# A change to a kernel

A Trainium2 kernel in raw Bass. Each change is traced through the code before it is run; then its result is given, and at the end why.

## The inputs

From the reference program:

~~~python
kernel_name = 'mk_recurrent_d1_jaxref_r4_aa4fe6'
_drawn_inputs = setup_inputs
def setup_inputs(seed: int=0):
    np.random.seed(seed)
    _w = jnp.asarray
    def _L0_attn_setup():
        import jax, jax.numpy as jnp
        import numpy as np
        D_MODEL = 512
        N_HEADS = 16
        SEQ_LEN = 512
        BATCH = 2
        BIAS_MAX = 8.0
        def alibi_bias(n_heads, seq_len, dtype):
            pos = jnp.arange(1 - seq_len, 1, dtype=dtype)
            m = jnp.arange(1, n_heads + 1, dtype=dtype) * (BIAS_MAX / n_heads)
            slopes = 1.0 / 2.0 ** m
            return pos[None, :] * slopes[:, None]
        key = jax.random.key(seed)
        k1, k2, k3 = jax.random.split(key, 3)
        s = 1.0 / np.sqrt(D_MODEL)
        x = jax.random.normal(k1, (BATCH, SEQ_LEN, D_MODEL), dtype=jnp.float32)
        Wqkv = jax.random.normal(k2, (3 * D_MODEL, D_MODEL), dtype=jnp.float32) * s
        b_qkv = jnp.zeros((3 * D_MODEL,), dtype=jnp.float32)
        Wout = jax.random.normal(k3, (D_MODEL, D_MODEL), dtype=jnp.float32) * s
        b_out = jnp.zeros((D_MODEL,), dtype=jnp.float32)
        return {'x': x, 'Wqkv': Wqkv, 'b_qkv': b_qkv, 'Wout': Wout, 'b_out': b_out}
    _L0_attn_in = _L0_attn_setup()
    def _L0_ffn_setup():
        import jax, jax.numpy as jnp
        import numpy as np
        DIM = 512
        HIDDEN = 2048
        NUM_EXPERTS = 2
        BATCH, SEQ = (4, 256)
        key = jax.random.key(seed)
        k1, k2, k3, k4 = jax.random.split(key, 4)
        x = jax.random.normal(k1, (BATCH, SEQ, DIM), dtype=jnp.float32)
        w_router = jax.random.normal(k2, (NUM_EXPERTS, DIM), dtype=jnp.float32) * (1.0 / np.sqrt(DIM))
        w_fc = jax.random.normal(k3, (NUM_EXPERTS, HIDDEN, DIM), dtype=jnp.float32) * (1.0 / np.sqrt(DIM))
        w_proj = jax.random.normal(k4, (NUM_EXPERTS, DIM, HIDDEN), dtype=jnp.float32) * (1.0 / np.sqrt(HIDDEN))
        return {'x': x, 'w_router': w_router, 'w_fc': w_fc, 'w_proj': w_proj}
    _L0_ffn_in = _L0_ffn_setup()
    _d = {'L0_attn_x': _L0_attn_in['x'], 'L0_attn_Wqkv': _L0_attn_in['Wqkv'], 'L0_attn_b_qkv': _L0_attn_in['b_qkv'], 'L0_attn_Wout': _L0_attn_in['Wout'], 'L0_attn_b_out': _L0_attn_in['b_out'], 'L0_ffn_w_router': _L0_ffn_in['w_router'], 'L0_ffn_w_fc': _L0_ffn_in['w_fc'], 'L0_ffn_w_proj': _L0_ffn_in['w_proj']}
    _x0 = _d['L0_attn_x']
    _d['L0_attn_x'] = jax.random.normal(jax.random.fold_in(jax.random.key(seed), 1), (8, 512, 512), dtype=_x0.dtype)
    del _x0
    return _d
def setup_inputs(seed=0):
    import zlib
    import numpy as np
    out = dict(_drawn_inputs(seed))
    spreads = {'L0_attn_b_qkv': (0.0, 0.1), 'L0_attn_b_out': (0.0, 0.1)}
    factors = {}
    for name, (base, spread) in spreads.items():
        noise = np.random.default_rng([zlib.crc32(name.encode()), seed]).standard_normal(out[name].shape)
        drawn = base * np.exp(spread * noise) if base else spread * noise
        out[name] = jnp.asarray(drawn.astype(out[name].dtype))
    for name, factor in factors.items():
        out[name] = (out[name] * factor).astype(out[name].dtype)
    return out
~~~

## The kernel

This version passes the check below. Parts that the changes do not touch are left out, as marked.

~~~python
import concourse.bass as bass
from concourse import mybir
from concourse.alu_op_type import AluOpType as ALU
from contextlib import ExitStack
import numpy as np
P = 128
B, S, D = 8, 512, 512
H, HD = 16, 32
TOK = B * S
KC = D // P
QB = S // P
HG = P // HD
NG = H // HG
NU = B * NG
E, HID = 2, 2048
HC = HID // 512
TT = 256
SLOTS = TOK // TT + 1
# ... lines 19 to 25 left out
F32, F16, I32 = mybir.dt.float32, mybir.dt.float16, mybir.dt.int32
# ... lines 27 to 30 left out
C_N = C_SLOT + SLOTS
(X_SWQ, X_RPM, X_SWO, X_SWR, X_PA, X_PM, X_PAO, X_PAR, X_CK, X_CC, X_CS, X_CR, X_T0, X_T1,
 X_S1, X_S2, X_CY, X_PA1, X_PA2, X_N) = range(20)
def constants():
# ... lines 35 to 41 left out
    slope = 2.0 ** (-(np.arange(H) + 1) * 8.0 / H)
# ... lines 43 to 46 left out
    c[:, C_NSL:C_NSL + H] = -slope[None, :]
    c[:, C_SLOT:C_SLOT + SLOTS] = TT * np.arange(SLOTS)[None, :] + P
    return c
def wait(eng, sem, value, apart=None):
    if isinstance(value, int) and value <= 0:
        return
    eng.wait_ge(sem, value)
    if apart is not None and not isinstance(value, int):
        eng.sem_inc(apart, 1)
def within(n, lo, hi):
    return not isinstance(n, int) or lo <= n < hi
def batches(eng, iteration):
    for b in range(-1, B + 1):
        iteration(b, b % 2)
WEIGHTS = ["q", "k", "logits", "v", "o"]
JOBS = [("q", 0, 2), ("ctx", -1, 3), ("k", 0, 2), ("q", 0, 3), ("k", 0, 3),
        ("o", -1, 0), ("x", 1, 0), ("ctx", 0, 0), ("o", -1, 1), ("x", 1, 1),
        ("x", 1, 2), ("o", -1, 2), ("o", -1, 3), ("x", 1, 3),
        ("q", 1, 0), ("ctx", 0, 1), ("k", 1, 0), ("logits", 1, 0), ("v", 1, 0),
        ("v", 1, 1), ("q", 1, 1), ("ctx", 0, 2), ("k", 1, 1), ("rank", 1, 0),
        ("v", 1, 2), ("v", 1, 3)]
# ... lines 68 to 74 stand in the diff
S_LEAD, M_LEAD, E_LEAD, N_LEAD = 4, 3, 2, 1
def job_exists(b, pos):
    return not isinstance(b, int) or 0 <= b + JOBS[pos][1] < B
def head_at(b, n):
    return (b, n) if 0 <= n < H else ((b + 1, n - H) if n >= H else (b - 1, n + H))
def attention_block(nc, ctx, io, sc, conf, esum, mall, eslot, eint, tint, ebase):
    with ExitStack() as mem:
        sb = lambda n, s, d: mem.enter_context(nc.sbuf_tensor(n, s, d))
        wqkv = sb("wqkv", [P, KC, 2, 3 * D], F16)
        pt = sb("pt", [P, 2, HG, CAUSAL], F32)
        pr = sb("pr", [P, HG, CAUSAL], F32)
        v = sb("v", [P, 2, QB, D], F32)
        qs = sb("qs", [P, 2, HG, S], F16)
        ks = sb("ks", [P, 2, HG, S], F16)
        cx = sb("cx", [P, NG, 2, S], F16)
# ... lines 90 to 93 left out
        xT = sb("xT", [P, 2, 2, KC, S], F16)
        stage = sb("stage", [P, 2, S], F32)
        pre = sb("pre", [P, 2, 2, S], F16)
        base = sb("base", [P, S], F32)
        so = sb("so", [P, QB, D], F32)
        wst = sb("wst", [P, 2048], F32)
        wout = sb("wout", [P, NG, 2, D], F16)
        wr = sb("wr", [P, KC, 2, E], F16)
# ... lines 102 to 105 left out
        nsl = sb("nsl", [P, H], F32)
        lt16 = sb("lt16", [P, P], F16)
        ones16 = sb("ones16", [P, P], F16)
# ... lines 109 to 112 left out
        tf = sb("tf", [P, SLOTS], F32)
# ... lines 114 to 129 left out
        e16 = sb("e16", [P, QB + 1], F16)
        epre = sb("epre", [P, QB + 1], F16)
# ... lines 132 to 142 left out
    names = ("const_in w_in wr_in bout_in largest absmax allmax scales biases w_split_hi w_split_lo setup "
             "ln_stats rstd_ready xn_ready xT_done xT_hi xT_lo V_done V_out "
             "qk_done qk_staged qk_hi qk_lo S_done ttr_done exp_done rden_done norm_done "
             "T_done T_act T_dve PV_done ctx_staged ctx_hi ctx_lo O_done O_evac "
             "R_done R_part R2_done logits_read rank_read e_ready nd_ready rexp_done meta_ready m_in wmax_in wmax_done "
             "apart_dve apart_sp apart_pool dve_link wm_link pool_link meta_out routed scaled "
# ... lines 149 to 176 left out
    def jobs(b, odd, step, kinds=("q", "k", "v", "x", "o", "logits", "rank")):
# ... lines 178 to 181 left out
    def att_sync(sp, ffn):
# ... lines 183 to 212 left out
        def iteration(b, odd):
# ... lines 214 to 231 left out
            if b == B:
                ffn["sync"](sp, range(0, 6))
# ... lines 234 to 246 left out
        ffn["sync"](sp, range(6, ffn["pieces"]))
        for i in range(QB):
            sp.wait_ge(s_out[i], 16 * (B + 1))
    def att_tensor(pe, ffn):
# ... lines 251 to 317 left out
        def scores(b, h):
            g, j = h // HG, h % HG
            par = g % 2
            n = (b * H + h) * QB
# ... lines 322 to 324 left out
            for i in range(QB):
                if i != 1:
                    wait(pe, s["ttr_done"], n - QB + max(i, 1) + 1)
# ... lines 328 to 330 left out
        def ptrans(b, g, j, r):
            if not within(b, 0, B):
                return
            h = b * H + g * HG + j
# ... lines 335 to 337 left out
            if r < 2:
                wait(pe, s["T_act"], h * 2 + r - 1)
            else:
                wait(pe, s["T_dve"], h)
# ... lines 342 to 349 left out
        def pv(b, g, par, psC):
            u = b * NG + g
            wait(pe, s["T_act"], (u + 1) * 8)
            wait(pe, s["T_dve"], (u + 1) * 4)
# ... lines 354 to 363 left out
        def iteration(b, odd):
            for step in range(H):
# ... lines 366 to 370 left out
                if not todo:
                    between()
                for n, p in enumerate(todo):
                    job(b, odd, p, between if n == 0 else lambda: None)
                ptrans(b, g, j, 2)
                hb, h = head_at(b, step + S_LEAD)
                if within(hb, 0, B):
                    scores(hb, h)
                for p in STEP[step]:
# ... lines 380 to 395 stand in the diff
        ffn["tensor"](pe)
    def att_scalar(act, ffn):
        def prepare():
            act.wait_ge(s["scales"], 1)
            for hi, _, src, c in weight_parts():
                nc.scalar.activation(hi, src, ACT.Copy, scale=sc[:, c:c + 1]).then_inc(s["w_split_hi"], 1)
            act.wait_ge(s["biases"], 1)
        def read_out(kind, b, i, par, ps):
            if kind in ("q", "k"):
# ... lines 405 to 407 left out
                nc.scalar.activation(stage[:, w, :], ps[:], ACT.Identity,
                                     bias=bqs[:, w * NG + i:w * NG + i + 1],
                                     scale=cq[:, i:i + 1] if w == 0 else sc[:, X_CK:X_CK + 1]
                                     ).then_inc(s["qk_staged"], 1)
            elif kind == "ctx":
# ... lines 413 to 415 left out
                nc.scalar.activation(cf[:], ps[:], ACT.Identity, bias=bqs[:, 2 * NG + i:2 * NG + i + 1],
                                     scale=sc[:, X_CC:X_CC + 1]).then_inc(s["ctx_staged"], 1)
            elif kind == "x":
# ... lines 419 to 423 left out
                nc.scalar.activation(xT[:, par, 0, :, i * P:(i + 1) * P],
                                     ps[:].rearrange("p (k n) -> p k n", k=KC),
                                     ACT.Copy, scale=1024.0).then_inc(s["xT_hi"], 1)
            elif kind == "v":
# ... lines 428 to 430 left out
                nc.scalar.activation(v[:, par, i, :], ps[:], ACT.Copy,
                                     scale=2.0 ** -19).then_inc(s["V_out"], 1)
        def iteration(b, odd):
            more = within(b, -1, B - 1)
            for step in range(H):
# ... lines 436 to 438 left out
                hd = b * H + step
                hb, h = head_at(b, step + E_LEAD)
                def turned(r):
# ... lines 442 to 449 left out
                    nc.scalar.activation(pt[:, g % 2, j, o:o + w], psT[r][:, 0:w], ACT.Copy
                                         ).then_inc(s["T_act"], 1)
                def exps(i):
# ... lines 453 to 455 left out
                    if i == 0:
                        wait(act, s["rden_done"], hb * H + h - HG + 1)
                    wait(act, s["ttr_done"], (hb * H + h) * QB + i + 1)
                    p_ = pr[:, h % HG, ROWOFF[i]:ROWOFF[i] + (i + 1) * P]
                    nc.scalar.activation(p_, p_, ACT.Exp, bias=mn[:, c:c + 1], scale=-1.0,
                                         accum_out=den[:, c:c + 1]).then_inc(s["exp_done"], 1)
                if j == 1:
                    for args in jobs(b, odd, step - 1, ("ctx",)):
                        read_out(*args)
                turned(0)
                exps(0)
                exps(1)
                turned(1)
                exps(2)
# ... lines 470 to 480 stand in the diff
        batches(act, iteration)
        ffn["scalar"](act)
    def att_vector(dve, ffn):
        n_setup = [0]
        def setup(ins):
            n_setup[0] += 1
            ins.then_inc(s["setup"], 1)
            dve.wait_ge(s["setup"], n_setup[0])
        nc.vector.memset(half[:], -0.5)
# ... lines 490 to 514 left out
        def prepare():
# ... lines 516 to 523 left out
            setup(ts(amr[:, 1:2], amr[:, 0:1], float(D), amr[:, 1:2], ALU.mult, ALU.add))
# ... lines 525 to 546 left out
            setup(ts(nsl[:], conf[:, C_NSL:C_NSL + H], x(X_T0), None, ALU.mult))
# ... lines 548 to 553 left out
        def route(part):
            LAST = SLOTS - 1
            if part == 0:
                setup(ts(n0[:, 0:1], esum[:, 0:1], -1.0, float(TOK), ALU.mult, ALU.add))
# ... lines 558 to 560 left out
            if part == 1:
                setup(ts(n0i[:, 0:1], n0i[:, 0:1], TOK - P, None, ALU.bitwise_and))
                setup(nc.vector.tensor_copy(n0[:, 1:3], n0i[:]))
                setup(ts(eslot[:], conf[:, C_SLOT:C_SLOT + SLOTS], n0[:, 0:1], None, ALU.is_gt))
                setup(ts(eslot[:, LAST:SLOTS], n0[:, 2:3], 1.0 / P, None, ALU.mult))
            if part == 2:
                setup(ts(n0[:, 3:4], n0[:, 1:2], -1.0, float(TOK - P), ALU.mult, ALU.add))
                setup(ts(tf[:], eslot[:], n0[:, 2:3], -1.0, ALU.mult, ALU.mult))
                setup(nc.vector.tensor_tensor(tf[:], tf[:], conf[:, C_SLOT:C_SLOT + SLOTS], ALU.add))
                setup(ts(tint[:], tf[:], 1.0 / P, -1.0, ALU.mult, ALU.add))
            if part == 3:
                setup(ts(tf[:, 0:1], eslot[:, LAST:SLOTS], n0[:, 3:4], n0[:, 1:2], ALU.mult, ALU.add))
                setup(ts(tint[:, LAST:SLOTS], tf[:, 0:1], 1.0 / P, None, ALU.mult))
                setup(ts(eint[:], eslot[:], eslot[:, 0:1], None, ALU.not_equal))
                setup(ts(ebase[:, 0:1], eslot[:, 0:1], 2.0 * HC, None, ALU.mult))
                ts(ebase[:, 1:2], eslot[:, 0:1], -2.0 * HC, 2.0 * HC, ALU.mult, ALU.add).then_inc(s["routed"], 1)
                dve.wait_ge(s["routed"], 1)
# ... lines 578 to 582 left out
        def weight_scales():
            dve.wait_ge(s["fam_spread"], 1)
            setup(ts(x(X_PA1, 2).bitcast(I32), psA[0][:, 0:2].bitcast(I32), 0x7F800000, None, ALU.bitwise_and))
            setup(nc.vector.reciprocal(x(X_S1, 2), x(X_PA1, 2)))
            setup(ts(x(X_S1, 2), x(X_S1, 2), 2.0 ** 14, None, ALU.mult))
            setup(nc.vector.tensor_tensor(x(X_CY), x(X_PA1), x(X_PA1), ALU.mult))
            setup(nc.vector.tensor_tensor(x(X_CY), x(X_CY), x(X_PA2), ALU.mult))
            ts(x(X_CY), x(X_CY), 2.0 ** -8, None, ALU.mult).then_inc(s["scaled"], 1)
        LINKS = 17
        def iteration(b, odd):
# ... lines 593 to 609 left out
            def read_out(kind, bj, i, pj, ps):
# ... lines 611 to 617 left out
                elif kind == "o":
                    wait(dve, s["O_done"], bj * QB + i + 2)
                    wait(dve, s_out[i], (bj + 1) * 16)
                    nc.vector.scalar_tensor_tensor(
                        out=so[:, i, :], in0=ps[:], scalar=x(X_CS),
                        in1=bout[:], op0=ALU.mult, op1=ALU.add).then_inc(s["O_evac"], 1)
# ... lines 624 to 632 left out
            def choose(psR):
# ... lines 634 to 644 left out
                for i in range(1, QB):
                    link(nc.vector.tensor_tensor(epre[:, i + 1:i + 2], epre[:, i:i + 1], ef[:, i:i + 1],
                                                 ALU.add))
                nc.vector.memset(t0[:, 0:1], 0.0).then_inc(s["e_ready"], 1)
            def place(psK):
# ... lines 650 to 652 left out
                nc.vector.tensor_scalar(rk[:], psK, esum[:, 0:1], None, ALU.add
# ... lines 654 to 657 left out
                link(ts(t1[:], tid[:], -1.0, float(TOK - 1), ALU.mult, ALU.add))
                link(nc.vector.tensor_tensor(t1[:], t1[:], ef[:, 0:QB], ALU.mult))
                link(nc.vector.tensor_tensor(t0[:], t0[:], t1[:], ALU.add))
                nc.vector.tensor_copy(pos[:], t0[:])
                nc.vector.tensor_copy(meta[:, :, 0], tid[:])
                link(ts(t1[:], ex[:], 1.0, None, ALU.add))
# ... lines 664 to 667 left out
                link(ts(tid[:], tid[:], float(S), None, ALU.add))
                nc.vector.memset(rk[:, 0:1], 0.0).then_inc(s["meta_ready"], 1)
            for step in range(H):
# ... lines 671 to 675 left out
                hd = b * H + step
                hb, h = head_at(b, step + M_LEAD)
                def turned(r):
# ... lines 679 to 686 left out
                    nc.vector.tensor_copy(pt[:, g % 2, j, o:o + w], psT[r][:, 0:w]
                                          ).then_inc(s["T_dve"], 1)
                def masked(i):
                    if not within(hb, 0, B):
                        return
                    if i == 0:
                        wait(dve, s["T_done"], (hb * H + h - HG + 1) * 3)
                    w = (i + 1) * P
                    c = (h % HG) * QB + i
                    wait(dve, s["S_done"], (hb * H + h) * QB + max(i, 1) + 1, s["apart_dve"])
                    nc.vector.tensor_tensor_reduce(
                        out=pr[:, h % HG, ROWOFF[i]:ROWOFF[i] + w], in0=rows[i],
                        in1=base[:, S - w:S], scale=nsl[:, h:h + 1], scalar=3e38,
                        op0=ALU.add, op1=ALU.min, accum_out=mn[:, c:c + 1]).then_inc(s["ttr_done"], 1)
                rb, rh = head_at(b, step + N_LEAD)
                if within(rb, 0, B):
                    wait(dve, s["exp_done"], (rb * H + rh + 1) * QB)
                    wait(dve, s["norm_done"], (rb * H + rh - HG + 1) * QB)
# ... lines 705 to 719 left out
                at = WMAX_AT if b < B - 1 else WMAX_LAST
# ... lines 721 to 726 left out
                    dve.wait_ge(s["wmax_done"], b * 4 + m + 1)
                    nc.vector.tensor_tensor(fam[:, c:c + 1], fam[:, c:c + 1], fam[:, 2:3], ALU.max
                                            ).then_inc(s["wm_link"], 1)
                    dve.wait_ge(s["wm_link"], b * 4 + m + 1)
                if j == (3 if g else 2):
                    pb, pg = (b, g - 1) if g else (b - 1, NG - 1)
                    if within(pb, 0, B):
                        wait(dve, s["ctx_staged"], pb * NG + pg + 1)
                        wait(dve, s["O_done"], pb * QB + 1)
# ... lines 736 to 757 stand in the diff
    def att_gpsimd(pool, ffn):
        def iteration(b, odd):
            nxt, par = b + 1, 1 - odd
            more = within(b, -1, B - 1)
            for step in range(H):
                g, j = step // HG, step % HG
                if isinstance(b, int) and b == -1 and step == 8:
                    pool.wait_ge(s["absmax"], 1)
                    nc.gpsimd.partition_all_reduce(amr[:, 0:4], am[:, 0:4], P, RMAX
                                                   ).then_inc(s["allmax"], 1)
                rb, rh = head_at(b, step + N_LEAD)
                if within(rb, 0, B):
                    wait(pool, s["rden_done"], rb * H + rh + 1, s["apart_pool"])
# ... lines 771 to 780 left out
                if more and step == 1:
                    wait(pool, s["ln_stats"], (nxt + 1) * QB, s["apart_pool"])
                    wait(pool, s["meta_ready"], nxt - 1, s["apart_pool"])
                    nc.gpsimd.tensor_scalar(veps[:], mv[:, :, 1], 1e-5, 1.0, ALU.add, ALU.mult
                                            ).then_inc(s["pool_link"], 1)
                    wait(pool, s["pool_link"], nxt + 1, s["apart_pool"])
                    nc.gpsimd.tensor_tensor(rstd[:, par, :], veps[:], half[:], ALU.pow
                                            ).then_inc(s["rstd_ready"], 1)
                pb, pg = (b, g - 1) if g else (b - 1, NG - 1)
                if j == (3 if g else 2) and within(pb, 0, B):
# ... lines 791 to 798 stand in the diff
                        nc.gpsimd.indirect_dma_start(
                            out=io["meta"], out_offset=bass.IndirectOffsetOnAxis(ap=pos[:, i:i + 1], axis=0),
                            in_=meta[:, i, :], in_offset=None).then_inc(s["meta_out"], 16)
        batches(pool, iteration)
        ffn["gpsimd"](pool)
    return s, s_out, stored, (att_sync, att_tensor, att_scalar, att_vector, att_gpsimd)
GR = HID // 256
LEAD = 2
def ahead_of(n, c, lead):
    return n + (c + lead) // GR, (c + lead) % GR
def halves(n):
    return 1 if n == SLOTS - 1 else TT // P
def ffn_block(nc, ctx, io, sc, conf, mall, eslot, eint, tint, ebase, rec, gidx, att, s_out, stored):
    sb = lambda n, s, d: ctx.enter_context(nc.sbuf_tensor(n, s, d))
    sem = lambda n: ctx.enter_context(nc.semaphore(n))
    bank = lambda n: ctx.enter_context(nc.psum_tensor(n, [P, 512], F32))
    NP = 2 * HC
    NH = TT // P
    HP, RING = 1024, 4
    wf = sb("wf", [P, E, NP, 2, 2048], F16)
    xg = sb("xg", [P, 4, NH, D], F32)
    wstage = sb("wstage", [P, RING, HP], F32)
# ... lines 821 to 829 stand in the diff
    miss = sb("miss", [P, NH], F32)
    psY1 = [bank("psY10"), bank("psY11")]
    psX = [bank("psX0"), bank("psX1")]
    psF = [bank("psF0"), bank("psF1")]
    psY = [[bank("psY00"), bank("psY01")], psY1]
    names = ("ws_hi ws_lo idx_ready ln_done X_done X_hi X_lo F_done f_relu f_sum "
             "a_ready U_hi U_lo Y_done z_ready g_tanh o_ready apart_pool f_link out_done").split()
    s = {n: sem("f_" + n) for n in names}
    w_in = [sem(f"wf_in{i}") for i in range(RING)]
    x_got = [sem(f"x_got{i}") for i in range(4)]
    s_got = [sem(f"s_got{i}") for i in range(2)]
    PRE, EARLY = 2, 6
    def arrived(n, r, ring):
# ... lines 843 to 850 stand in the diff
        order += [h for h in (4 * m + 4, 4 * m + 5) if h < E * NP * 2] + [4 * m + 2, 4 * m + 3]
    arrival = {h: k + 1 for k, h in enumerate(order)}
    def weights_due(n, c):
        at = n * GR + c
        if at < 0 or at >= GR * PRE:
            return range(0)
        return range(max(EARLY, 5 + 2 * at), min(7 + 2 * at, len(order)))
    stored_as = []
    def load(sp, due):
        if 0 in due:
            sp.wait_ge(att["routed"], 1)
            sp.wait_ge(att["qk_done"], 2 * NU)
            sp.wait_ge(att["V_done"], QB * B)
            sp.wait_ge(att["R_done"], B)
            for e in range(E):
                stored_as.append(sp.value_load(ebase[0:1, e:e + 1], min_val=0, max_val=NP))
        for k in due:
            n = order[k]
# ... lines 869 to 871 left out
            sp.dma_start(wstage[:, k % RING, :], io["wf"][bass.ds(stored_as[n // 2 // NP] + n // 2 % NP, 1), :, c:c + HP]
                         .rearrange("o p n -> (o p) n")).then_inc(w_in[k % RING], 16)
    def xtrans(pe, n, h):
        k = n * NH + h
        if k == 0:
            pe.wait_ge(att["ttr_done"], B * H * QB)
        wait(pe, s["ln_done"], k + 1)
        wait(pe, s["X_lo"], k - NH + 1)
        for kc in range(KC):
# ... lines 881 to 887 stand in the diff
            return wf[:, bass.ds(e, 1), piece, hl, c:c + n].rearrange("p o n -> p (o n)")
        def up(n, r, c, e):
            t, hc = n * GR + c, c // 2
            if c == 0:
                wait(pe, s["X_lo"], n * NH + halves(n))
            if n < PRE:
                wait(pe, s["ws_lo"], arrival[4 * (n * HC + hc) + 1])
            wait(pe, s["f_sum"], t - 1)
            tn = halves(n) * P
            for k in range(2):
                col = (2 * (c % 2) + k) * P
                m = 0
                for hl, parts in ((0, (0, 1)), (1, (0,))):
                    for kc in range(KC):
                        for x in parts:
                            last = nc.tensor.matmul(psF[c % 2][:, k * TT:k * TT + tn],
# ... lines 904 to 906 left out
            last.then_inc(s["F_done"], 1)
        def down(n, r, c, e):
            t, hc = n * GR + c, c // 2
            if n == 1 and c == 0:
                pe.wait_ge(att["O_evac"], B * QB)
# ... lines 912 to 915 left out
            wait(pe, s["U_lo"], t + 1)
            for k in range(2):
                q = 2 * (c % 2) + k
                for m, (x, hl) in enumerate(((0, 0), (1, 0), (0, 1))):
                    for h in range(halves(n)):
                        last = nc.tensor.matmul(psY[r % 2][h][:], aT[:, c % 4, x, k, h * P:(h + 1) * P],
                                                w(e, 2 * hc + 1, hl, q * 512, 512),
                                                start=(c == 0 and k == 0 and m == 0),
                                                stop=(c == GR - 1 and k == 1 and m == 2))
            last.then_inc(s["Y_done"], 1)
        def step(n, r):
            here, ahead = within(n, 0, SLOTS), within(n + 1, 0, SLOTS)
            e0 = expert(n) if here else None
            e1 = expert(n + 1) if ahead else None
            for c in range(GR):
                nu, cu = ahead_of(n, c, LEAD)
                if within(nu, 0, SLOTS):
                    up(nu, r + (cu < c), cu, e1 if cu < c else e0)
                if c in (1, 3) and n >= 0 and ahead and (c - 1) // 2 < halves(n + 1):
# ... lines 935 to 944 stand in the diff
                act.wait_ge(att["scaled"], 1)
                act.wait_ge(att["qk_done"], 2 * NU)
                act.wait_ge(att["V_done"], QB * B)
            if k == EARLY:
                act.wait_ge(att["O_done"], QB * B + 1)
                act.wait_ge(att["O_evac"], QB * B)
            e, q, h = order[k] // (2 * NP), order[k] // 2 % NP, order[k] % 2 * HP
            act.wait_ge(w_in[k % RING], (k // RING + 1) * 16)
            c = X_S1 + q % 2
            nc.scalar.activation(wf[:, e, q, 0, h:h + HP], wstage[:, k % RING, :], ACT.Copy,
                                 scale=sc[:, c:c + 1]).then_inc(s["ws_hi"], 1)
    def turn_hi(act, n, h, r):
        if n == 0 and h == 0:
            for w in range(2):
                act.wait_ge(stored[w], 16 * NU)
        wait(act, s["X_done"], n * NH + h + 1)
        if h == 0:
            wait(act, s["F_done"], (n - 1) * GR)
# ... lines 963 to 975 stand in the diff
            wait(act, s["Y_done"], t - 3)
            nc.scalar.activation(aT[:, c % 4, 0, :, 0:halves(n) * P], part(a[:, c % 2, :], n), ACT.Copy
                                 ).then_inc(s["U_hi"], 1)
        def step(n, r):
            for c in range(GR):
                split_hi(act, weights_due(n, c))
                if c in (2, 4) and 0 <= n < SLOTS - 1 and (c - 2) // 2 < halves(n + 1):
                    turn_hi(act, n + 1, (c - 2) // 2, r + 1)
                nh, ch = ahead_of(n, c, 1)
                if within(nh, 0, SLOTS):
# ... lines 986 to 999 stand in the diff
    stt = nc.vector.scalar_tensor_tensor
    LK = 4
    def split_lo(dve, due):
        for k in due:
            e, q, h = order[k] // (2 * NP), order[k] // 2 % NP, order[k] % 2 * HP
            dve.wait_ge(s["ws_hi"], k + 1)
            c = X_S1 + q % 2
            stt(out=wf[:, e, q, 1, h:h + HP], in0=wstage[:, k % RING, :], scalar=sc[:, c:c + 1],
                in1=wf[:, e, q, 0, h:h + HP], op0=ALU.mult, op1=ALU.subtract).then_inc(s["ws_lo"], 1)
    def fetch(dve, n, r):
        tile = dve.value_load(tint[0:1, bass.ds(n, 1)], min_val=0, max_val=TOK // P - halves(n))
        src = mall[:, bass.ds(tile, halves(n)), :].rearrange("p h c -> p (h c)")
        nc.vector.tensor_copy(rec[:, r % 4, 0:halves(n) * MROW], src)
        nc.vector.tensor_copy(gidx[:, r % 4, 0:halves(n)], src.rearrange("p (h c) -> p h c", c=MROW)[:, :, 0]
                              ).then_inc(s["idx_ready"], 1)
    def norm(dve, n, h, r):
# ... lines 1016 to 1021 stand in the diff
           rec[:, r1, h * MROW + 4:h * MROW + 5], ALU.subtract, ALU.mult).then_inc(s["ln_done"], 1)
    def turn_lo(dve, n, h, r):
        wait(dve, s["X_hi"], n * NH + h + 1)
        stt(out=xT[:, r % 2, 1, :, h * P:(h + 1) * P],
# ... lines 1026 to 1041 stand in the diff
            tn = halves(n) * P
            tt(aT[:, c % 4, 1, :, 0:tn], part(a[:, c % 2, :], n), aT[:, c % 4, 0, :, 0:tn], ALU.subtract).then_inc(s["U_lo"], 1)
        def step(n, r):
            done = within(n - 1, 0, SLOTS)
            k = [0]
            rm = (r - 1) % 4
            field = lambda f: rec[:, rm, :].rearrange("p (h c) -> p h c", c=MROW)[:, :, f]
            def link(ins):
                k[0] += 1
                ins.then_inc(s["f_link"], 1)
                dve.wait_ge(s["f_link"], (n - 1) * LK + k[0])
            for c in range(GR):
                split_lo(dve, weights_due(n, c))
                if done and c == 0:
                    wait(dve, s["Y_done"], n * GR)
                    wait(dve, s["out_done"], (n - 1) * 16 * NH)
                    for h in range(halves(n - 1)):
                        ts(z[:, h, :], psY[rm % 2][h][:], rec[:, rm, h * MROW + 1:h * MROW + 2], x(X_CY),
                           ALU.mult, ALU.mult).then_inc(s["z_ready"], 1)
                if c in (2, 4) and 0 <= n < SLOTS - 1 and (c - 2) // 2 < halves(n + 1):
                    turn_lo(dve, n + 1, (c - 2) // 2, r + 1)
                nh, ch = ahead_of(n, c, 1)
                if within(nh, 0, SLOTS):
# ... lines 1065 to 1071 stand in the diff
                        dve.wait_ge(s["z_ready"], (n - 1) * NH + h + 1)
                        tt(sg[:, rm % 2, h, :], z[:, h, :], sg[:, rm % 2, h, :], ALU.mult)
                    link(ts(miss[:], field(2), eslot[:, bass.ds(n - 1, 1)], float(OOB), ALU.not_equal, ALU.mult))
                    link(tt(oidx[:], miss[:], field(0), ALU.add))
                if done and c == 1:
                    for h in range(halves(n - 1)):
                        wait(dve, s["g_tanh"], (n - 1) * NH + h + 1)
                        link(stt(out=z[:, h, :], in0=gt[:, h, :], scalar=1.0, in1=sg[:, rm % 2, h, :],
                                 op0=ALU.add, op1=ALU.mult))
                        stt(out=z[:, h, :], in0=z[:, h, :], scalar=0.5, in1=xg[:, rm, h, :],
                            op0=ALU.mult, op1=ALU.add).then_inc(s["o_ready"], 1)
                    dve.wait_ge(s["o_ready"], (n - 1) * NH + halves(n - 1))
                if c == 0 and 0 <= n < SLOTS - 2:
                    fetch(dve, n + 2, r + 2)
# ... lines 1086 to 1092 stand in the diff
                out=dst[:, h, :], out_offset=None, in_=src,
                in_offset=bass.IndirectOffsetOnAxis(ap=gidx[:, r % 4, h:h + 1], axis=0)).then_inc(sm, 16)
    def gather_x(pool, n, r, which):
        if n == 0 and which[0] == 0:
            pool.wait_ge(att["xT_done"], QB * B)
        wait(pool, s["idx_ready"], n + 1, s["apart_pool"])
        gather(xg[:, r % 4, :, :], io["x"], n, r, x_got[r % 4], which)
    def ffn_gpsimd(pool):
        def step(n, r):
            rm = (r - 1) % 4
            for c in range(GR):
                nu, cu = ahead_of(n, c, LEAD)
                if within(nu, 0, SLOTS):
                    wait(pool, s["f_sum"], nu * GR + cu + 1, s["apart_pool"])
                    at = part(a[:, cu % 2, :], nu)
                    nc.gpsimd.tensor_tensor(at, at, at, ALU.mult).then_inc(s["a_ready"], 1)
                if c == 1 and within(n - 1, 0, SLOTS):
                    for h in range(halves(n - 1)):
                        wait(pool, s["o_ready"], (n - 1) * NH + h + 1, s["apart_pool"])
                        nc.gpsimd.indirect_dma_start(
                            out=io["out"], out_offset=bass.IndirectOffsetOnAxis(ap=oidx[:, h:h + 1], axis=0),
                            in_=z[:, h, :], in_offset=None, bounds_check=TOK - 1, oob_is_err=False
                        ).then_inc(s["out_done"], 16)
                if c == (0 if n >= 0 else GR - 2) and within(n + 2, 1, SLOTS):
                    gather_x(pool, n + 2, r + 2, range(halves(n + 2)))
                if c == 2 and within(n, 0, SLOTS):
                    if n == 0:
# ... lines 1120 to 1128 stand in the diff
    io = {"x": x, "wqkv": wqkv, "bqkv": bqkv, "wout": wout, "bout": bout, "wr": wr, "wf": wf,
          "const": const, "out": out,
          "s": nc.dram_tensor("attn_out", [TOK, D], F32).ap(),
          "meta": nc.dram_tensor("route", [TOK, MROW], F32).ap(),
          "qk": nc.dram_tensor("qk_parts", [2, 2, 2, P, S], F16).ap()}
    with ExitStack() as ctx:
        sc = ctx.enter_context(nc.sbuf_tensor("sc", [P, X_N], F32))
        conf = ctx.enter_context(nc.sbuf_tensor("conf", [P, C_N], F32))
        esum = ctx.enter_context(nc.sbuf_tensor("esum", [P, 1], F32))
        mall = ctx.enter_context(nc.sbuf_tensor("mall", [P, TOK // P, MROW], F32))
        eslot = ctx.enter_context(nc.sbuf_tensor("eslot", [P, SLOTS], F32))
        eint = ctx.enter_context(nc.sbuf_tensor("eint", [P, SLOTS], I32))
        tint = ctx.enter_context(nc.sbuf_tensor("tint", [P, SLOTS], I32))
        ebase = ctx.enter_context(nc.sbuf_tensor("ebase", [P, E], I32))
        rec = ctx.enter_context(nc.sbuf_tensor("rec", [P, 4, TT // P * MROW], F32))
        gidx = ctx.enter_context(nc.sbuf_tensor("gidx", [P, 4, TT // P], I32))
        att, s_out, stored, programs = attention_block(nc, ctx, io, sc, conf, esum, mall, eslot, eint, tint, ebase)
        ffn = ffn_block(nc, ctx, io, sc, conf, mall, eslot, eint, tint, ebase, rec, gidx, att, s_out, stored)
# ... lines 1147 to 1149 left out
        def _(sp):
            att_sync(sp, ffn)
        @block.tensor
        def _(pe):
            att_tensor(pe, ffn)
        @block.scalar
        def _(act):
            att_scalar(act, ffn)
        @block.vector
        def _(dve):
            att_vector(dve, ffn)
        @block.gpsimd
        def _(pool):
            att_gpsimd(pool, ffn)
# ... lines 1164 to 1189 left out
~~~

## The check

Each version is built for the chip and then run in the instruction-level simulator with its race detector on. The run must end, and the outputs must be finite and agree with the reference within bounds. A version can fail by a data race, a semaphore race, a deadlock, NaN or inf, wrong values, a read of memory that it has not written, or a refusal by the build. The simulator fills memory that was never written with NaN and refuses most reads of bytes that still belong to an earlier tile.

## Change 1, to the kernel above

~~~diff
--- before.py
+++ after.py
@@ -68,7 +68,7 @@
 STEP = [(0, 1), (2,), (3,), (4,), (5, 6, 7), (8, 9), (10, 11), (12, 13),
         (14, 15), (16,), (17, 18), (19,), (20, 21), (22, 23), (24,), (25,)]
 WMAX_AT = (5, 8, 12, 14)
-WMAX_LAST = (2, 4, 9, 11)
+WMAX_LAST = (2, 4, 7, 9)
 ROUTE_AT = (1, 3, 5, 6)
 NJOB = len(JOBS)
 ABANKS = 2
@@ -380,16 +380,18 @@
                     if JOBS[p][0] == "ctx" and job_exists(b, p):
                         db = JOBS[p][1]
                         pv(b + db, JOBS[p][2], (odd + db) % 2, bank(b, p))
-                if b == B - 1 and step == 12:
+                if b == B - 1 and step == 10:
                     pe.wait_ge(s["wm_link"], 4 * B)
                     pe.wait_ge(s["O_evac"], (B - 1) * QB)
                     nc.tensor.transpose(psA[0][0:2, 0:P], fam[:, 0:2], conf[:, C_ID:C_ID + P]).then_inc(s["fam_turned"], 1)
-                if b == B - 1 and step == 13:
+                if b == B - 1 and step == 11:
                     pe.wait_ge(s["fam_row"], 1)
                     nc.tensor.matmul(psA[0][:, 0:2], ones2[:], famd[:], start=True, stop=True
                                      ).then_inc(s["fam_spread"], 1)
-                if b == B - 1 and step >= 14:
-                    ffn["xtrans"](pe, 0, step - 14)
+                if b == B - 1 and step in (13, 14):
+                    ffn["xtrans"](pe, 0, step - 13)
+                if b == B and step == 0:
+                    ffn["first_up"](pe)
         pe.sem_inc(s["O_done"], 1)
         pe.wait_ge(s["const_in"], 16)
         batches(pe, iteration)
@@ -470,11 +472,14 @@
                 for args in jobs(b, odd, step):
                     read_out(*args)
                 exps(3)
-                if (b, step) in ((B - 1, 15), (B, 0)):
-                    ffn["split_hi"](act, range(2 * (step == 0), 2 * (step == 0) + 2))
-                if b == B and step in (0, 2):
-                    ffn["turn_hi"](act, 0, step // 2, 0)
-                    ffn["split_hi"](act, range(4 + step // 2, 5 + step // 2))
+                if b == B - 1 and step in (14, 15):
+                    ffn["turn_hi"](act, 0, step - 14, 0)
+                    ffn["split_hi"](act, range(step - 14, step - 13))
+                if b == B and step == 0:
+                    ffn["split_hi"](act, range(2, 4))
+                if b == B and step in (1, 2):
+                    ffn["split_hi"](act, range(3 + step, 4 + step))
+                    ffn["relu"](act, 0, step - 1)
                 if more and step == 12:
                     wait(act, s["nd_ready"], b + 2)
                     nc.scalar.activation(ex[:], nd[:], ACT.Exp).then_inc(s["rexp_done"], 1)
@@ -736,22 +741,27 @@
                         nc.vector.tensor_copy(cx[:, pg, 0, :], cf[:]).then_inc(s["ctx_hi"], 1)
                 if b == B - 1 and step in ROUTE_AT:
                     route(ROUTE_AT.index(step))
-                if b == B - 1 and step in (8, 10):
+                if b == B - 1 and step in (7, 10):
                     dve.wait_ge(s["m_in"], 16)
-                    ffn["fetch"](dve, step // 2 - 4, step // 2 - 4)
-                if b == B - 1 and step == 13:
+                    ffn["fetch"](dve, step // 9, step // 9)
+                if b == B - 1 and step == 11:
                     weight_row()
+                if b == B - 1 and step == 12:
                     ffn["norm"](dve, 0, 0, 0)
+                    weight_scales()
                 if b == B - 1 and step == 14:
-                    weight_scales()
-                if b == B - 1 and step == 15:
                     ffn["norm"](dve, 0, 1, 0)
-                    ffn["split_lo"](dve, range(0, 2))
+                if b == B - 1 and step in (14, 15):
+                    ffn["turn_lo"](dve, 0, step - 14, 0)
+                    ffn["split_lo"](dve, range(step - 14, step - 13))
                 if b == B and step == 0:
                     ffn["split_lo"](dve, range(2, 4))
-                if b == B and step in (1, 3):
-                    ffn["turn_lo"](dve, 0, step // 2, 0)
-                    ffn["split_lo"](dve, range(4 + step // 2, 5 + step // 2))
+                if b == B and step == 2:
+                    ffn["total"](dve, 0, 0)
+                    ffn["split_lo"](dve, range(4, 5))
+                if b == B and step == 3:
+                    ffn["total"](dve, 0, 1)
+                    ffn["split_lo"](dve, range(5, 6))
             assert not more or k[0] == LINKS, k[0]
         batches(dve, iteration)
         ffn["vector"](dve)
@@ -791,8 +801,8 @@
                     wait(pool, s["ctx_hi"], pb * NG + pg + 1, s["apart_pool"])
                     nc.gpsimd.tensor_tensor(cx[:, pg, 1, :], cf[:], cx[:, pg, 0, :], ALU.subtract
                                             ).then_inc(s["ctx_lo"], 1)
-                if b == B - 1 and step in (10, 12):
-                    ffn["gather_x"](pool, 0, 0, (step // 2 - 5,))
+                if b == B - 1 and step in (8, 9):
+                    ffn["gather_x"](pool, 0, 0, (step - 8,))
                 if more and step in (14, 15):
                     wait(pool, s["meta_ready"], nxt + 1, s["apart_pool"])
                     for i in (2 * step - 28, 2 * step - 27):
@@ -821,9 +831,9 @@
     xT = sb("xT2", [P, 2, 2, KC, TT], F16)
     xn = sb("xn2", [P, D], F32)
     sg = sb("sg", [P, 2, NH, D], F32)
-    aT = sb("aT", [P, 4, 2, 2, TT], F16)
     rl = sb("rl", [P, 2, 2 * TT], F32)
     a = sb("a", [P, 2, 2 * TT], F32)
+    aT = sb("aT", [P, 4, 2, 2, TT], F16)
     z = sb("z", [P, NH, D], F32)
     gt = sb("gt", [P, NH, D], F32)
     oidx = sb("oidx", [P, NH], I32)
@@ -843,8 +853,8 @@
         return (n - (r % ring) + ring) * (16 * NH // ring) - 16 * (NH - halves(n))
     def part(t, n):
         return t.rearrange("p (k n) -> p k n", k=2)[:, :, 0:halves(n) * P]
-    def slots(eng, step):
-        for n in range(-1, SLOTS + 1):
+    def slots(step, first=0):
+        for n in range(first, SLOTS + 1):
             step(n, n % 4)
     order = [0, 1]
     for m in range(E * HC):
@@ -881,7 +891,7 @@
             last = nc.tensor.transpose(psX[h][:, kc * P:(kc + 1) * P], xn[:, kc * P:(kc + 1) * P],
                                        conf[:, C_ID:C_ID + P])
         last.then_inc(s["X_done"], 1)
-    def ffn_tensor(pe):
+    def ffn_tensor(pe, first):
         def expert(n):
             return pe.value_load(eint[0:1, bass.ds(n, 1)], min_val=0, max_val=1)
         def w(e, piece, hl, c, n):
@@ -935,10 +945,13 @@
                     xtrans(pe, n + 1, (c - 1) // 2)
                 if here:
                     down(n, r, c, e0)
-        pe.wait_ge(att["T_act"], B * H * 2)
-        pe.wait_ge(att["T_dve"], B * H)
-        pe.wait_ge(att["routed"], 1)
-        slots(pe, step)
+        if first:
+            pe.wait_ge(att["T_act"], B * H * 2)
+            pe.wait_ge(att["T_dve"], B * H)
+            pe.wait_ge(att["routed"], 1)
+            step(-1, 3)
+        else:
+            slots(step)
     def split_hi(act, due):
         for k in due:
             if k == 0:
@@ -963,13 +976,13 @@
         nc.scalar.activation(xT[:, r % 2, 0, :, h * P:(h + 1) * P],
                              psX[h][:].rearrange("p (k n) -> p k n", k=KC), ACT.Copy, scale=1024.0
                              ).then_inc(s["X_hi"], 1)
+    def relu(act, n, c):
+        t = n * GR + c
+        wait(act, s["F_done"], t + 1)
+        wait(act, s["f_sum"], t - 1)
+        nc.scalar.activation(part(rl[:, c % 2, :], n), part(psF[c % 2][:], n), ACT.Relu, scale=2.0 ** -28
+                             ).then_inc(s["f_relu"], 1)
     def ffn_scalar(act):
-        def relu(n, c):
-            t = n * GR + c
-            wait(act, s["F_done"], t + 1)
-            wait(act, s["f_sum"], t - 1)
-            nc.scalar.activation(part(rl[:, c % 2, :], n), part(psF[c % 2][:], n), ACT.Relu, scale=2.0 ** -28
-                                 ).then_inc(s["f_relu"], 1)
         def ahi(n, c):
             t = n * GR + c
             wait(act, s["a_ready"], t + 1)
@@ -986,14 +999,15 @@
                     ahi(nh, ch)
                 nu, cu = ahead_of(n, c, LEAD)
                 if within(nu, 0, SLOTS):
-                    relu(nu, cu)
+                    relu(act, nu, cu)
                 if c == 0 and within(n - 1, 0, SLOTS):
                     for h in range(halves(n - 1)):
                         wait(act, s["z_ready"], (n - 1) * NH + h + 1)
                         nc.scalar.activation(gt[:, h, :], z[:, h, :], ACT.Tanh, scale=0.5
                                              ).then_inc(s["g_tanh"], 1)
         act.wait_ge(att["O_evac"], QB * B)
-        slots(act, step)
+        ahi(0, 0)
+        slots(step)
     ts = nc.vector.tensor_scalar
     tt = nc.vector.tensor_tensor
     x = lambda c, n=1: sc[:, c:c + n]
@@ -1016,6 +1030,8 @@
         r1 = r % 4
         if h == 0:
             wait(dve, x_got[r1], arrived(n, r1, 4))
+            if n == 0:
+                dve.wait_ge(att["ttr_done"], B * H * QB)
             dve.wait_ge(s["idx_ready"], n + 1)
         wait(dve, s["X_done"], n * NH + h)
         ts(xn[:], xg[:, r1, h, :], rec[:, r1, h * MROW + 3:h * MROW + 4],
@@ -1026,16 +1042,16 @@
             in0=psX[h][:].rearrange("p (k n) -> p k n", k=KC), scalar=1024.0,
             in1=xT[:, r % 2, 0, :, h * P:(h + 1) * P],
             op0=ALU.mult, op1=ALU.subtract).then_inc(s["X_lo"], 1)
+    def total(dve, n, c):
+        t = n * GR + c
+        wait(dve, s["f_relu"], t + 1)
+        wait(dve, s["U_lo"], t - 1)
+        wait(dve, s["U_hi"], t - 1)
+        nc.vector.scalar_tensor_tensor(out=part(a[:, c % 2, :], n), in0=part(psF[c % 2][:], n),
+                                       scalar=2.0 ** -28, in1=part(rl[:, c % 2, :], n),
+                                       op0=ALU.mult, op1=ALU.add
+                                       ).then_inc(s["f_sum"], 1)
     def ffn_vector(dve):
-        def total(n, c):
-            t = n * GR + c
-            wait(dve, s["f_relu"], t + 1)
-            wait(dve, s["U_lo"], t - 1)
-            wait(dve, s["U_hi"], t - 1)
-            nc.vector.scalar_tensor_tensor(out=part(a[:, c % 2, :], n), in0=part(psF[c % 2][:], n),
-                                           scalar=2.0 ** -28, in1=part(rl[:, c % 2, :], n),
-                                           op0=ALU.mult, op1=ALU.add
-                                           ).then_inc(s["f_sum"], 1)
         def alo(n, c):
             t = n * GR + c
             wait(dve, s["U_hi"], t + 1)
@@ -1065,7 +1081,7 @@
                     alo(nh, ch)
                 nu, cu = ahead_of(n, c, LEAD)
                 if within(nu, 0, SLOTS):
-                    total(nu, cu)
+                    total(dve, nu, cu)
                 if done and c == 0:
                     wait(dve, s_got[rm % 2], arrived(n - 1, rm, 2))
                     for h in range(halves(n - 1)):
@@ -1086,7 +1102,8 @@
                 if c in (0, 2) and 0 <= n < SLOTS - 1 and c // 2 < halves(n + 1):
                     norm(dve, n + 1, c // 2, r + 1)
             assert not done or k[0] == 2 + halves(n - 1), k[0]
-        slots(dve, step)
+        alo(0, 0)
+        slots(step)
     def gather(dst, src, n, r, sm, which):
         for h in which:
             nc.gpsimd.indirect_dma_start(
@@ -1120,9 +1137,10 @@
                         for i in range(QB):
                             pool.wait_ge(s_out[i], 16 * (B + 1))
                     gather(sg[:, r % 2, :, :], io["s"], n, r, s_got[r % 2], range(halves(n)))
-        slots(pool, step)
+        slots(step, -1)
         pool.wait_ge(s["out_done"], ((SLOTS - 1) * NH + 1) * 16)
-    return {"sync": load, "pieces": len(order), "xtrans": xtrans, "tensor": ffn_tensor, "split_hi": split_hi,
+    return {"sync": load, "pieces": len(order), "xtrans": xtrans, "first_up": lambda pe: ffn_tensor(pe, True),
+            "tensor": lambda pe: ffn_tensor(pe, False), "relu": relu, "total": total, "split_hi": split_hi,
             "turn_hi": turn_hi, "scalar": ffn_scalar, "split_lo": split_lo, "fetch": fetch, "norm": norm,
             "turn_lo": turn_lo, "vector": ffn_vector, "gather_x": gather_x, "gpsimd": ffn_gpsimd}
 def build(nc, x, wqkv, bqkv, wout, bout, wr, wf, const, out):
~~~

### Trace

1. Hunks in order.
 - `WMAX_LAST` goes from (2,4,9,11) to (2,4,7,9).
 - PE: fam transpose and spread move to steps 10 and 11 of b=7, xtrans to 13 and 14; `first_up` enters at b=8 step 0.
 - ACT: turn_hi with split_hi(0), (1) at b=7 steps 14, 15; split 2,3 at b=8 step 0; split 4, 5 with relu(0,0), (0,1) at steps 1, 2.
 - DVE: fetch at 7 and 10, weight_row 11, norm(0,0) with weight_scales 12, norm(0,1) 14, turn_lo at 14 and 15, total at b=8 steps 2 and 3.
 - Pool: gathers at 8 and 9.
 - SBUF: `aT` moves behind `rl` and `a`.
 - `slots` starts at 0 except on Pool; relu and total are hoisted; `ahi(0,0)` and `alo(0,0)` precede the slots; norm gains a `ttr_done` wait.

2. SBUF overlay. FFN tensors reuse the attention tensors' range after `mem` closes. In bytes from that base:
 - Attention: wqkv 0–24576, pt to 65536 (CAUSAL=1280), pr to 86016, v to 102400, qs, ks, cx to 126976, then lines 90–93 are unseen.
 - FFN: wf 0–131072, xg to 147456, wstage to 163840, xT2 to 172032, xn2 to 174080, sg to 182272. Now rl is 182272–186368, a to 190464, aT to 198656.
 - If the unseen lines hold 20480 bytes, xT equals wstage, stage+pre equals xT2, base equals xn2, so equals sg, wst equals old aT (new rl+a), and wout equals old rl+a (new aT). The existing waits fit this: load waits for the xT readers, turn_hi for `stored`, the sg gather for `s_out`.

3. Does the early rl or a write hit a live buffer? With this layout it hits wst, probably used for the wmax pieces. The last wmax is at DVE step 9 of b=7. ACT waits `att["scaled"]`, which DVE increments at step 12 after `wm_link`. The relu write at b=8 step 1 follows that. Under the old order rl would have lain in wout, which O jobs still read at b=8; the swap removes that. The aT writes follow `act.wait_ge(att["O_evac"], QB * B)`, and alo follows U_hi. Ordered.

4. xn2 over base: norm(0,0) writes at step 12. The last mask, h=15, is issued at DVE step 12 (M_LEAD 3), ahead of the norm. The new wait is `ttr_done` >= 8*16*4 = 512, and these increments come from instructions already issued. PE emits those scores at step 11, before the fam matmul. No cycle.

5. fam chain. PE step 10 waits `wm_link` 32 (DVE step 9) and `O_evac` 28. DVE step 11's weight_row needs fam_turned. PE step 11 ends with the spread, after fam_row. DVE step 12 reads psA[0]. Does PE step 12 overwrite psA[0]? STEP[12]=(20,21), and position 21 is ctx(0,2), which exists at b=7. `bank` is unseen. The passing order wrote psA[0] after that same pv in step 12, waiting only on wm_link and O_evac, neither covering ACT's read of that ctx. Had its bank been psA[0], that would have conflicted; so the pv apparently uses psA[1].
   Position 15, ctx(0,1) at step 8, is read out by ACT in step 9 before `turned(0)`. PE step 10's ptrans waits on T_act h*2-1 and beyond, which follow that read in ACT's strict FIFO. The o jobs of batch 6 are covered by `O_evac` 28. Nothing further uses psA[0] until b=8.

6. Route and fetch: ROUTE_AT ends at 6, so `fetch(0)` at 7 (7//9=0) sees tint; 10//9=1. It waits `m_in`. The meta stores leave Pool at b=6 steps 14 and 15. Where SP issues the load is left out (lines 214–231), so a hold-up between it and DVE step 7 cannot be excluded; nothing printed shows one. The third wmax at step 7 has the same limit.

7. Gathers at Pool steps 8 and 9 need idx_ready 1 (DVE step 7) and xT_done 32. x jobs for batch 7 ran in iteration 6. norm waits arrived(0,0,4) = 4*8 = 32, two gathers of 16. The xg slot 0 range was already taken while cf was in use, so only the x-side buffers matter, and xT_done stands before it.

8. Steps 13–15. PE 13 xtrans(0,0) waits ttr_done 512 and ln_done 1. ACT 14 turn_hi waits X_done 1; F_done target is -8, skipped. DVE 14: norm(0,1) waits X_done 1, turn_lo waits X_hi 1, split_lo(0) waits ws_hi 1. PE 14 xtrans(0,1) waits ln_done 2. ACT 15 waits X_done 2, DVE 15 X_hi 2. Every edge points backward in schedule. ACT split_hi(0) needs w_in from SP's b=8 part, gated by routed, qk_done 64, V_done 32, R_done 8, all reached by about step 3 of b=7 or earlier. Loads 4 and 5 reuse ring slots whose ws_lo values 1 and 2 come from DVE 14 and 15; the slot wait is in unseen lines.
   wf pieces: order=[0,1,4,5,2,3,8,...]. The first six occupy q=0,2,1, bytes 0–24576, exactly wqkv. k=6 is q=4 at 32768 in pt, and keeps its O_done/O_evac wait.

9. first_up: `step(-1,3)` has here False and ahead True. c=6 and 7 give up(0,·,0) and up(0,·,1). They wait X_lo 2 and ws_lo arrival[1]=2, both reached at DVE 15. T_act 256 and T_dve 128 come from step 15 of ACT and DVE, so score and transpose PSUM banks are idle when psF is written; ttr_done 512 was waited in xtrans. psY1, allocated first, fits psA by the n==1 `O_evac` wait in down, so psF does not meet the o jobs. `expert(0)` reads eint after `routed`.

10. Could b=8 deadlock? ACT 1 relu(0,0) waits F_done 1 from PE step 0. DVE 2 total waits f_relu 1; DVE 3 waits f_relu 2 from ACT 2. Neither PE step 0 nor SP's load waits on any of these. split_hi(4) needs load 4, which needs DVE 14. All proceeds.

11. Did dropping n=-1 lose work? ACT did relu(0,0), relu(0,1) and ahi(0,0); DVE did alo(0,0) and two totals; weights_due is empty there; norm, fetch and turn need n>=0. All are reissued once. Pool keeps -1 for the squares and gather_x(1). PE's n=0 c=0 does up(0,2): f_sum 1, ws_lo arrival[5]=4. Increments of F_done, f_relu, f_sum and U_hi match the counts. alo(0,0) before slots waits U_hi 1, from ACT's ahi after a_ready 1, from Pool after f_sum 1. Closed.

12. Names: relu and total are closures in ffn_block with `act`/`dve` passed at every call; `part` is defined there, and the returned keys match their callers. No dtype or shape changes, and the space total is unchanged.

13. Weighing: the riskiest new access is early rl/a over wst, closed by the `att["scaled"]` wait and the aT swap. Next is psA[0] read beside the step-12 pv. SP's placement of the m_in and wmax loads stays unseen. No printed line leads to a fault, so the forecast is a pass.

Verdict before the run: it passes the check (chance of passing: 82 in 100).

### Result

The version passed the check. It also gave the right result on a Trainium2 chip.

## Why change 1 passed

A near version failed with a data race:

~~~text
RaceCondition: Single-core race (core 0)
WRITE(xn2) without proper synchronization with prior op READ(base) which is DVE instruction #1856, but this WRITE is only synchronized with DVE instructions through #1848.
[cut]
~~~

From that version to this one:

~~~diff
--- before.py
+++ after.py
@@ -1031,4 +1031,6 @@
         if h == 0:
             wait(dve, x_got[r1], arrived(n, r1, 4))
+            if n == 0:
+                dve.wait_ge(att["ttr_done"], B * H * QB)
             dve.wait_ge(s["idx_ready"], n + 1)
         wait(dve, s["X_done"], n * NH + h)
~~~

The tightest spot is `norm(0,0)` on Vector. It moves from step 13 to step 12, where the last head's masks (12 + `M_LEAD` 3 = 15) are issued just before it.

Those `tensor_tensor_reduce` instructions read `in1=base[:, S - w:S]`. `norm` writes `xn[:]`, which is `xn2`. The message names `WRITE(xn2)` against `READ(base)`, so the two share bytes.

Both run on Vector, but the checker does not accept issue order. It found the write synchronized only through #1848, while the reader is #1856.

The near version lacks exactly `dve.wait_ge(att["ttr_done"], B * H * QB)` under `n == 0`. The target is 8·16·4 = 512, which includes the last mask. All 512 increments come from instructions issued earlier, so the wait cannot deadlock.

In the earlier kernel `weight_row()` stood at step 13 ahead of `norm`, after those masks. Its own waits likely gave the order, though its body is left out. Moving it to step 11 puts it before them.

The deciding rule, that on Vector a same-engine write after a read needs proper synchronization and not mere issue order, comes from the message. The Trainium skill's VectorE page measures only same-engine read-after-write hazards. The near version on a chip: not run.

The trace in hindsight. The forecast was right. Step 4 decided it: it pairs `xn2` with `base`, places the head 15 masks at step 12 and closes them with `ttr_done` 512.

Step 8 is false where it lists "routed, qk_done 64, V_done 32, R_done 8, all reached by about step 3 of b=7 or earlier". `routed` is incremented in `route(3)`, and `ROUTE_AT` puts that at step 6. The later load is unaffected.

Step 2 assumed 20480 unseen bytes; the message supports its `xn2` over `base` result. Step 5 inferred the `pv` bank without seeing `bank`, step 6 left SP's `m_in` and wmax loads open, and step 7 guessed what lies under `xg`. The passing run shows no conflict there in the simulator but does not prove those guesses.

To carry over. When an instruction that writes reused SBUF is moved earlier on its own engine, find the last reader of the old tensor and check that a completed wait covering that reader, or for a reader on the same engine an explicit drain, rather than mere issue order, still stands before the write. Include waits inside neighbouring helpers that moved away.
